# A change to a kernel

A Trainium2 kernel in Tile. Each change is traced through the code before it is run; then its result is given, and at the end why.

## The kernel

This version passes the check below. Parts that the changes do not touch are left out, as marked.

~~~python
from contextlib import ExitStack
import concourse.bass as bass
import concourse.tile as tile
from concourse import mybir
from concourse.masks import make_identity
from concourse._compat import with_exitstack
F32 = mybir.dt.float32
U32 = mybir.dt.uint32
AF = mybir.ActivationFunctionType
ALU = mybir.AluOpType
AX = mybir.AxisListType
PSUM = bass.MemoryType.PSUM
DRAM = bass.MemoryType.DRAM
P = 128
EPS = 1e-5
BLK = 16
def _layernorm(nc, small, src, dst, mhalf):
    st = small.tile([P, 6], F32, tag="st", name="st")
    nc.vector.bn_stats(st, src)
    mv = small.tile([P, 2], F32, tag="mv", name="mv")
    nc.vector.bn_aggr(mv, st)
    ve = small.tile([P, 1], F32, tag="ve", name="ve")
    nc.vector.tensor_scalar(ve, mv[:, 1:2], EPS, None, ALU.add)
    rstd = small.tile([P, 1], F32, tag="rstd", name="rstd")
    nc.gpsimd.tensor_tensor(rstd, ve, mhalf, ALU.pow)
    nc.vector.tensor_scalar(dst, src, mv[:, 0:1], rstd, ALU.subtract, ALU.mult)
def _clamp_gate(nc, pool, out, src, mul):
    sgn = pool.tile([P, src.shape[-1]], F32, tag="sgn", name="sgn")
    nc.vector.tensor_scalar(sgn, src, 0.0, 2.0 * mul, ALU.is_ge, ALU.mult)
    mag = pool.tile([P, src.shape[-1]], F32, tag="mag", name="mag")
    nc.scalar.activation(mag, src, AF.Abs)
    nc.vector.tensor_scalar(mag, mag, 0.25, None, ALU.max)
    nc.vector.scalar_tensor_tensor(out, sgn, mul, mag, ALU.subtract, ALU.mult)
def _fp4_steps(nc, work, small, src, dst, n, slope0, first):
    nb = n // BLK
    blocks = lambda t: t.rearrange("p (b k) -> p b k", k=BLK)
    spread = lambda t: t.unsqueeze(2).to_broadcast([P, nb, BLK])
    magic = float(2**21 + 1)
    t = {}
    def scales():
        am = small.tile([P, nb], F32, tag="am", name="am")
        nc.vector.tensor_reduce(am, blocks(src), AX.X, ALU.max, apply_absolute_value=True)
        sc = t["sc"] = small.tile([P, nb], F32, tag="sc", name="sc")
        nc.vector.tensor_scalar(sc, am, 1.0 / 6.0, 1e-12, ALU.mult, ALU.max)
        rs = small.tile([P, nb], F32, tag="rs", name="rs")
        nc.vector.reciprocal(rs, sc)
        xn = t["xn"] = work.tile([P, n], F32, tag="xn", name="xn")
        first.tensor_tensor(blocks(xn), blocks(src), spread(rs), ALU.mult)
    def leads():
        a = t["a"] = work.tile([P, n], F32, tag="a", name="a")
        nc.scalar.activation(a, t["xn"], AF.Abs)
        e = t["e"] = work.tile([P, n], F32, tag="e", name="e")
        nc.scalar.activation(e, a, AF.Identity, bias=slope0, scale=2.2)
    def rounds():
        a, e, xn = t.pop("a"), t.pop("e"), t["xn"]
        nc.vector.scalar_tensor_tensor(e, a, 2.0, e, ALU.add, ALU.max)
        nc.vector.tensor_scalar(e.bitcast(U32), e.bitcast(U32), 0xFFE00000, None, ALU.bitwise_and)
        nc.vector.scalar_tensor_tensor(xn, e, magic, xn, ALU.mult, ALU.add)
        nc.vector.scalar_tensor_tensor(xn, e, -magic, xn, ALU.mult, ALU.add)
    def values():
        xn = t.pop("xn")
        to = xn if dst is None else dst
        nc.gpsimd.tensor_tensor(blocks(to), blocks(xn), spread(t.pop("sc")), ALU.mult)
        return to
    return scales, leads, rounds, values
def _fp4(*args):
    for step in _fp4_steps(*args):
        step()
@with_exitstack
def mamba_then_fp4_ffn(
    ctx: ExitStack,
    tc: tile.TileContext,
    x: bass.AP,
# ... lines 74 to 87 left out
):
    nc = tc.nc
    L, DM = x.shape
    DI = w_outT.shape[0]
    FF = w_gate.shape[0]
    NS = a_log.shape[2]
    RK = w_dtT.shape[0]
    NK = DM // P
    ND = DI // P
    NF = FF // P
    T = 512
    NJ = T // P
    NC = L // T
    NH = 4
    DH = ND // NH
    GN = 2
    NG = NS // GN
    glob = ctx.enter_context(tc.tile_pool(name="glob", bufs=1))
    dram = ctx.enter_context(tc.tile_pool(name="dram", bufs=1, space=DRAM))
    small = ctx.enter_context(tc.tile_pool(name="small", bufs=4))
    ident = glob.tile([P, P], F32, tag="ident", name="ident")
    make_identity(nc, ident)
    mhalf = glob.tile([P, 1], F32, tag="mhalf", name="mhalf")
    nc.gpsimd.memset(mhalf, -0.5)
    eps = glob.tile([P, 1], F32, tag="eps", name="eps")
    nc.gpsimd.memset(eps, EPS)
    slope0 = glob.tile([P, 1], F32, tag="slope0", name="slope0")
    nc.gpsimd.memset(slope0, -1.72)
    sc = glob.tile([P, NK], F32, tag="silu_c", name="silu_c")
    mo = [dram.tile([T, DM], F32, tag=f"mo_{k}", name=f"mo_{k}") for k in range(NC)]
    wqs = {
        key: dram.tile([P, a, b], F32, tag=f"wq_{key}", name=f"wq_{key}")
        for key, a, b in (("g", NK, FF), ("u", NK, FF))
    }
    rows = dram.tile([3, DM], F32, tag="rows", name="rows")
    with ExitStack() as ma:
        wp = ma.enter_context(tc.tile_pool(name="wa", bufs=1))
        xp = ma.enter_context(tc.tile_pool(name="xp", bufs=3))
        xcp = ma.enter_context(tc.tile_pool(name="xcp", bufs=2 * ND + 4))
        zp = ma.enter_context(tc.tile_pool(name="zp", bufs=2))
        w_o = wp.tile([P, ND, DM], F32, tag="w_o", name="w_o")
        cw = wp.tile([P, ND, 4], F32, tag="cw", name="cw")
        bdt = wp.tile([P, ND], F32, tag="bdt", name="bdt")
        dsk = wp.tile([P, ND], F32, tag="dsk", name="dsk")
        na = wp.tile([P, ND, NS], F32, tag="na", name="na")
        state = wp.tile([P, ND, NS], F32, tag="state", name="state")
        tail = wp.tile([P, ND, 3], F32, tag="tail", name="tail")
        sa = wp.tile([P, NK], F32, tag="sa", name="sa")
        ca1 = wp.tile([P, NK], F32, tag="ca1", name="ca1")
        wi = ma.enter_context(tc.tile_pool(name="wi", bufs=1))
        w_in = wi.tile([P, NK, 2 * DI], F32, tag="w_in", name="w_in")
        w_xp = wi.tile([P, ND, RK + 2 * NS], F32, tag="w_xp", name="w_xp")
        w_dt = wi.tile([RK, DI], F32, tag="w_dt", name="w_dt")
        s1 = ma.enter_context(tc.tile_pool(name="s1", bufs=1))
        s2 = ma.enter_context(tc.tile_pool(name="s2", bufs=2))
        scr = ma.enter_context(tc.tile_pool(name="scr", bufs=2, space=DRAM))
        SLOT_S = NG * DH
        SLOT_C = NH * SLOT_S
        NSLOT = NC * SLOT_C
        hT, xcs, bcd, dbcs, deltas, dus, zs, ys, bct, xts, pend = ({} for _ in range(11))
        events = {}
        BEGIN, MID, GAP, END = range(4)
        def at(slot, moment, fn, *args):
            events.setdefault((slot, moment), []).append((fn, args))
        def run(slot, moment):
            for fn, args in events.pop((slot, moment), ()):
                fn(*args)
        pools = {}
        def run_all(slot):
            for moment in range(4):
                run(slot, moment)
        def mm_tile(name):
            return pools["mm"].tile([P, T], F32, tag="mm", name=name)
        def cv_tile(name):
            return pools["cv"].tile([P, T], F32, tag="cv", name=name)
        def load_x(k, j):
            xt = xp.tile([P, DM], F32, tag="x", name=f"x_{k}_{j}")
            nc.sync.dma_start(xt, x[k * T + j * P : k * T + (j + 1) * P, :])
            xts["n", k, j] = xt
        def norm_sum(k, j):
            xt = xts["n", k, j]
            su = small.tile([P, 1], F32, tag="su", name="su")
            nc.scalar.activation(xt, xt, AF.Copy, accum_out=su)
            nm = small.tile([P, 1], F32, tag="nm", name="nm")
            nc.scalar.activation(nm, su, AF.Copy, scale=-1.0 / DM)
            pend["nm", k, j] = nm
        def norm_var(k, j):
            xt, nm = xts["n", k, j], pend["nm", k, j]
            xh = s1.tile([P, DM], F32, tag="xh", name=f"xh_{k}_{j}")
            ss = small.tile([P, 1], F32, tag="ss", name="ss")
            nc.scalar.activation(xh, xt, AF.Square, bias=nm, accum_out=ss)
            ve = small.tile([P, 1], F32, tag="ve", name="ve")
            nc.scalar.activation(ve, ss, AF.Identity, bias=eps, scale=1.0 / DM)
            pend["ve", k, j] = ve
            pend["xh", k, j] = xh
        def norm_rstd(k, j):
            rstd = small.tile([P, 1], F32, tag="rstd", name="rstd")
            nc.gpsimd.tensor_tensor(rstd, pend.pop(("ve", k, j)), mhalf, ALU.pow)
            pend["rstd", k, j] = rstd
        def norm_x(k, j):
            nm, rstd = pend.pop(("nm", k, j)), pend.pop(("rstd", k, j))
            off = small.tile([P, 1], F32, tag="off", name="off")
            nc.scalar.activation(off, nm, AF.Copy, scale=rstd)
            nc.scalar.activation(
                pend["xh", k, j], xts.pop(("n", k, j)), AF.Identity, bias=off, scale=rstd
            )
        def norm_t(k, j):
            if j == 0:
                hT[k] = s2.tile([P, NK, T], F32, tag="hT", name=f"hT_{k}")
            xh = pend.pop(("xh", k, j))
            pt = cv_tile(f"pt_{k}_{j}")
            for f in range(NK):
                nc.tensor.transpose(pt[:, f * P : (f + 1) * P], xh[:, f * P : (f + 1) * P], ident)
            pend["pt", k, j] = pt
        def norm_out(k, j):
            pt = pend.pop(("pt", k, j))
            for f in range(NK):
                nc.scalar.activation(
                    hT[k][:, f, j * P : (j + 1) * P], pt[:, f * P : (f + 1) * P],
                    AF.Identity, bias=sa[:, f : f + 1], scale=ca1[:, f : f + 1],
                )
        def in_proj(k, o, ps):
            for f in range(NK):
                nc.tensor.matmul(
                    ps, lhsT=w_in[:, f, o : o + P], rhs=hT[k][:, f, :],
                    start=(f == 0), stop=(f == NK - 1),
                )
        def conv_mm(k, d):
            v = cv_tile(f"cv_{k}_{d}")
            in_proj(k, d * P, v)
            pend["v", k, d] = v
        def conv_diag(k, d):
            taps = s1.tile([P, 4, P], F32, tag="taps", name=f"taps_{k}_{d}")
            for i in range(4):
                nc.scalar.activation(taps[:, i, :], ident, AF.Copy, scale=cw[:, d, i : i + 1])
            pend["taps", k, d] = taps
        def conv_raw(k, d):
            v = pend["v", k, d]
            raw = s2.tile([P, T + 3], F32, tag="raw", name=f"raw_{k}_{d}")
            nc.scalar.activation(raw[:, 3 : T + 3], v, AF.Copy)
            nc.scalar.activation(raw[:, 0:3], tail[:, d, :], AF.Copy)
            nc.scalar.activation(tail[:, d, :], v[:, T - 3 : T], AF.Copy)
            pend["raw", k, d] = raw
        def conv_taps(k, d):
            v, raw, taps = pend["v", k, d], pend["raw", k, d], pend.pop(("taps", k, d))
            for i in range(4):
                nc.tensor.matmul(
                    v, lhsT=taps[:, i, :], rhs=raw[:, i : i + T], start=(i == 0), stop=(i == 3)
                )
        def conv_act(k, d):
            nc.scalar.activation(pend["raw", k, d][:, 0:T], pend["v", k, d], AF.Tanh)
        def conv_out(k, d):
            v, raw = pend.pop(("v", k, d)), pend.pop(("raw", k, d))
            xc = xcp.tile([P, T], F32, tag="xc", name=f"xc_{k}_{d}")
            nc.vector.scalar_tensor_tensor(xc, raw[:, 0:T], 1.0, v, ALU.add, ALU.mult)
            xcs[k, d] = xc
        def x_proj(k, half):
            if half == 0:
                pend["pb", k] = mm_tile(f"pb_{k}")
            pb = pend["pb", k]
            for d in range(half * (ND // 2), (half + 1) * (ND // 2)):
                nc.tensor.matmul(
                    pb[: RK + 2 * NS, :], lhsT=w_xp[:, d, :], rhs=xcs[k, d],
                    start=(d == 0), stop=(d == ND - 1),
                )
        def x_proj_0(k, _):
            x_proj(k, 0)
        def x_proj_1(k, _):
            x_proj(k, 1)
        def x_proj_out(k, _=None):
            pb = pend.pop(("pb", k))
            dbc = s1.tile([RK + 2 * NS, T], F32, tag="dbc", name=f"dbc_{k}")
            nc.scalar.activation(dbc, pb[: RK + 2 * NS, :], AF.Copy)
            bc = scr.tile([2 * NS, T], F32, tag="bc", name=f"bc_{k}")
            nc.sync.dma_start(bc, dbc[RK:, :])
            dbcs[k], bcd[k] = dbc, bc
        def prep_mm(k, h):
            for i in range(DH):
                d = h * DH + i
                pd = mm_tile(f"pd_{k}_{d}") if i % 2 else cv_tile(f"pd_{k}_{d}")
                nc.tensor.matmul(
                    pd, lhsT=w_dt[:, d * P : (d + 1) * P], rhs=dbcs[k][:RK, :], start=True, stop=True
                )
                pend["pd", k, d] = pd
        def prep(k, h):
            delta = s2.tile([P, DH, T], F32, tag="delta", name=f"delta_{k}_{h}")
            for i in range(DH):
                d = h * DH + i
                nc.scalar.activation(
                    delta[:, i, :], pend.pop(("pd", k, d)), AF.Softplus, bias=bdt[:, d : d + 1]
                )
            deltas[k, h] = delta
        def make_du(k, d):
            h, i = divmod(d, DH)
            du = pools["du"].tile([P, T], F32, tag="du", name=f"du_{k}_{h}_{i}")
            nc.gpsimd.tensor_tensor(du, deltas[k, h][:, i, :], xcs[k, h * DH + i], ALU.mult)
            dus[k, h, i] = du
        def z_mm(k, m):
            h, j = m // 2, m % 2 * 2
            pz = mm_tile(f"pz_{k}_{h}_{j}").rearrange("p (b n) -> p b n", b=2)
            o = DI + h * DH * P
            for b in range(2):
                t0 = (j + b) * P
                for f in range(NK):
                    nc.tensor.matmul(
                        pz[:, b, :], lhsT=hT[k][:, f, t0 : t0 + P], rhs=w_in[:, f, o : o + DH * P],
                        start=(b == 0 and f == 0), stop=(f == NK - 1), skip_group_check=True,
                    )
            pend["z", k, h, j] = pz
        def z_act(k, m):
            h, j = m // 2, m % 2 * 2
            if j == 0:
                zs[k, h] = zp.tile([P, NJ, DH * P], F32, tag="z", name=f"z_{k}_{h}")
            nc.scalar.activation(zs[k, h][:, j : j + 2, :], pend["z", k, h, j], AF.Tanh, scale=0.5)
        def z_out(k, m):
            h, j = m // 2, m % 2 * 2
            z = zs[k, h][:, j : j + 2, :]
            nc.vector.scalar_tensor_tensor(z, z, 1.0, pend.pop(("z", k, h, j)), ALU.add, ALU.mult)
        def skip_act(k, d):
            dx = s1.tile([P, T], F32, tag="dx", name=f"dx_{k}_{d}")
            nc.scalar.activation(dx, xcs[k, d], AF.Copy, scale=dsk[:, d : d + 1])
            pend["dx", k, d] = dx
        def add_y(k, h, i, src, start, stop):
            y = ys[k, h]
            for j in range(NJ):
                nc.tensor.matmul(
                    y[:, j, i * P : (i + 1) * P], lhsT=src[:, j * P : (j + 1) * P], rhs=ident,
                    start=start and j % 2 == 0, stop=stop, is_transpose=True, skip_group_check=True,
                )
        def skip(k, d):
            h, i = divmod(d, DH)
            add_y(k, h, i, pend.pop(("dx", k, d)), False, False)
        def gate(k, m):
            h, j = m // 2, m % 2 * 2
            z = zs[k, h][:, j : j + 2, :]
            nc.vector.tensor_tensor(z, z, ys[k, h][:, j : j + 2, :], ALU.mult)
        def gate_t(k, d):
            h, i = divmod(d, DH)
            pg = mm_tile(f"pgt_{k}_{h}_{i}")
            for j in range(NJ):
                nc.tensor.transpose(
                    pg[:, j * P : (j + 1) * P], zs[k, h][:, j, i * P : (i + 1) * P], ident
                )
            pend["pg", k, h, i] = pg
        def gate_out(k, d):
            h, i = divmod(d, DH)
            nc.scalar.activation(xcs[k, h * DH + i], pend.pop(("pg", k, h, i)), AF.Copy)
        def out_mm(k, j, half):
            if half == 0:
                pend["po", k, j] = mm_tile(f"po_{k}_{j}")
            for d in range(half * (ND // 2), (half + 1) * (ND // 2)):
                nc.tensor.matmul(
                    pend["po", k, j], lhsT=xcs[k, d][:, j * P : (j + 1) * P], rhs=w_o[:, d, :],
                    start=(d == 0), stop=(d == ND - 1),
                )
        def out_0(k, j):
            out_mm(k, j, 0)
        def out_1(k, j):
            out_mm(k, j, 1)
        def out_keep(k, j):
            po = xp.tile([P, DM], F32, tag="x", name=f"po_{k}_{j}")
            nc.scalar.activation(po, pend.pop(("po", k, j)), AF.Copy)
            nc.sync.dma_start(mo[k][j * P : (j + 1) * P, :], po)
        FAR = (1, 3, 5, 9, 11, 13)
        LATER = (7, 7, 5, 10, 5, 16, 6, 3, 11, 8, 8, 8, 7, 9, 3, 3)
        def where(slot):
            k, r = divmod(slot, SLOT_C)
            h, r = divmod(r, SLOT_S)
            g, i = divmod(r, DH)
            return k, h, g, i
        def load_bc(n):
            k, h, g, _ = where(n * DH)
            for b, pool in enumerate((pools["b"], pools["c"])):
                t = pool.tile([P, GN, T], F32, tag="bc", name=f"bc{b}_{n}")
                src = bcd[k][b * NS + g * GN : b * NS + (g + 1) * GN, :]
                nc.sync.dma_start(t, src.partition_broadcast(P))
                bct[n, b] = t
        def make_db(slot):
            k, h, g, i = where(slot)
            db = pools["db"].tile([P, GN, T], F32, tag="db", name=f"db_{slot}")
            nc.gpsimd.tensor_tensor(
                db, bct[slot // DH, 0], dus[k, h, i].unsqueeze(1).to_broadcast([P, GN, T]), ALU.mult
            )
            pend["db", slot] = db
        def make_da(slot, q):
            k, h, g, i = where(slot)
            d, n = h * DH + i, g * GN + q
            if q == 0:
                pend["da", slot] = pools["da"].tile([P, GN, T], F32, tag="da", name=f"da_{slot}")
            nc.scalar.activation(
                pend["da", slot][:, q, :], deltas[k, h][:, i, :], AF.Exp, scale=na[:, d, n : n + 1]
            )
        def add_up(slot, hc):
            k, h, g, i = where(slot)
            if g == 0 and i == 0:
                ys[k, h] = pools["y"].tile([P, NJ, DH * P], F32, tag="y", name=f"y_{k}_{h}")
            for q in range(GN):
                add_y(k, h, i, hc[:, q, :], g == 0 and i == 0 and q == 0, g == NG - 1 and q == GN - 1)
        def unit(slot):
            k, h, g, i = where(slot)
            d = h * DH + i
            r = slot % SLOT_S
            far = r in FAR
            db = pend.pop(("db", slot))
            da = hs = pend.pop(("da", slot))
            to = pools["h"].tile([P, GN, T], F32, tag="hp", name=f"hp_{slot}") if far else hs
            if ("carry", slot - 1) in pend:
                nc.scalar.activation(*pend.pop(("carry", slot - 1)), AF.Copy)
            for q in range(GN):
                n = g * GN + q
                nc.vector.tensor_tensor_scan(
                    to[:, q, :], da[:, q, :], db[:, q, :], state[:, d, n : n + 1],
                    ALU.mult, ALU.add,
                )
            if slot + 1 < NSLOT:
                make_da(slot + 1, 0)
            carry = state[:, d, g * GN : (g + 1) * GN]
            run(slot, MID)
            if slot + 1 < NSLOT:
                make_da(slot + 1, 1)
            run(slot, GAP)
            if slot + 2 < NSLOT:
                make_db(slot + 2)
            c_rows = bct[slot // DH, 1]
            if far:
                nc.gpsimd.tensor_copy(carry, to[:, :, T - 1])
                nc.gpsimd.tensor_tensor(to, to, c_rows, ALU.mult)
                add = slot, to
            else:
                hc = pools["h"].tile([P, GN, T], F32, tag="hc", name=f"hc_{slot}")
                if r + 1 in FAR:
                    pend["carry", slot] = carry, hs[:, :, T - 1]
                else:
                    nc.vector.tensor_copy(carry, hs[:, :, T - 1])
                nc.vector.tensor_tensor(hc, hs, c_rows, ALU.mult)
                add = slot, hc
            if LATER[r] < 4:
                add_up(*add)
            else:
                at(slot + LATER[r] // 4, LATER[r] % 4, add_up, *add)
            if i == DH - 1:
                del bct[slot // DH, 0], bct[slot // DH, 1]
            run(slot, END)
        TABLE = {
# ... lines 432 to 471 left out
        steps = {
            "norm": (load_x, norm_sum, norm_var, norm_rstd, norm_x, norm_t, norm_out),
            "conv": (conv_mm, conv_raw, conv_diag, conv_taps, conv_act, conv_out),
            "x_proj": (x_proj_0, x_proj_1, x_proj_out),
            "prep": (prep_mm, prep),
            "du": (make_du,),
# ... lines 478 to 497 left out
        with tc.tile_pool(name="modp", bufs=1, side="right") as mp, tc.tile_pool(
            name="rawp", bufs=3, side="right"
        ) as rp, tc.tile_pool(name="qp", bufs=2, side="right") as qp, tc.tile_pool(
            name="xnp", bufs=3, side="right"
        ) as xnp, tc.tile_pool(name="qsm", bufs=3, side="right") as qsm, tc.tile_pool(
            name="p1", bufs=1, space=PSUM
        ) as p1, tc.tile_pool(name="p2", bufs=2, space=PSUM) as p2, tc.tile_pool(
            name="p3", bufs=3, space=PSUM
        ) as p3:
            pools.update(mm=p2, cv=p3)
            halves = {}
            def on(h, fn, *args):
                halves.setdefault(h, []).append((fn, args))
            class Work:
                @staticmethod
                def tile(shape, dtype, tag, name):
                    full = (xnp if tag == "xn" else qp).tile([P, 2 * DM], dtype, tag=tag, name=name)
                    return full[:, : shape[1]]
            cc = mp.tile([P, NK], F32, tag="cc", name="cc")
# ... lines 517 to 522 left out
            def fetch(m):
                if m >= len(items):
                    return
                _, src, r, nr = items[m]
                raw = rp.tile([P, 2 * DM], F32, tag="raw", name=f"wraw_{m}")[:, : nr * DM]
                nc.sync.dma_start(
                    raw.rearrange("p (b n) -> p b n", b=nr),
                    src[r * P : (r + nr) * P, :].rearrange("(b p) n -> p b n", p=P),
                )
                state_of[m] = _fp4_steps(
                    nc, Work, qsm, raw, None, raw.shape[1], slope0, nc.gpsimd
                )
            def step(m, n):
                state_of[m, n] = state_of[m][n]()
            def turn(m):
                q = state_of.pop((m, 3))
                state_of[m, "pt"] = pts = []
                for b in range(items[m][3]):
                    pt = p2.tile([P, NK, P], F32, tag="pt", name=f"pt_{m}_{b}")
                    for f in range(NK):
                        o = b * DM + f * P
                        nc.tensor.transpose(pt[:, f, :], q[:, o : o + P], ident)
                    pts.append(pt)
            def keep(m):
                key, _, r, _ = items[m]
                for b, pt in enumerate(state_of.pop((m, "pt"))):
                    wt = qp.tile([P, NK, P], F32, tag="wt", name=f"wt_{m}_{b}")
                    nc.scalar.activation(wt, pt, AF.Copy)
                    nc.sync.dma_start(wqs[key][:, :, (r + b) * P : (r + b + 1) * P], wt)
            gates = {}
            def mod_fetch(idx, b):
                wm = mp.tile([P, 2, DM], F32, tag="wm", name=f"wm_{idx}_{b}")
                nc.sync.dma_start(
                    wm,
                    wmod[b * 2 * P : (b + 1) * 2 * P, idx * DM : (idx + 1) * DM].rearrange(
                        "(k p) n -> p k n", p=P
                    ),
                )
                state_of["mod"] = wm
            def mod_mm(idx, b):
                wm = state_of.pop("mod")
                if b == 0:
                    gates[idx] = mm_tile(f"mod_{idx}")
                for k in range(2):
                    nc.tensor.matmul(
                        gates[idx], lhsT=scb[:, 2 * b + k, :], rhs=wm[:, k, :],
                        start=(b == 0 and k == 0), stop=(b == 1 and k == 1),
                    )
            def mod_row(idx):
                row = mp.tile([P, DM], F32, tag="row", name=f"row{idx}")[0:1, :]
                nc.vector.tensor_scalar(row, gates.pop(idx)[0:1, :], float(idx - 3), None, ALU.add)
                nc.sync.dma_start(rows[idx - 3 : idx - 2, :], row)
            def gate_row():
                nc.sync.dma_start(rows[2:3, :], gates["b"][0:1, :])
            def mod_gate(idx, key, mul):
                gates[key] = mp.tile([P, DM], F32, tag={"a": "gate", "b": "row"}[key], name=f"gate_{key}")
                _clamp_gate(nc, mp, gates[key], gates.pop(idx), mul)
            def gate_wo(d):
                nc.gpsimd.tensor_tensor(w_o[:, d, :], w_o[:, d, :], gates["a"], ALU.mult)
            wm = [w_o[:, idx * NK : (idx + 1) * NK, :] for idx in range(2)]
            pc2 = p1.tile([P, 2, NK], F32, tag="pc", name="pc")
            def shift_scale(idx):
                pc = pc2[:, idx, :]
                for f in range(NK):
                    for k in range(NK):
                        nc.tensor.matmul(
                            pc[:, f : f + 1], lhsT=wm[idx][:, k, f * P : (f + 1) * P],
                            rhs=sc[:, k : k + 1], start=(k == 0), stop=(k == NK - 1),
                        )
            def shift_scale_out():
                nc.vector.tensor_copy(sa, pc2[:, 0, :])
                nc.vector.tensor_scalar(ca1, pc2[:, 1, :], 1.0, None, ALU.add)
            def load_wm(idx):
                nc.sync.dma_start(
                    wm[idx], wmod[:, idx * DM : (idx + 1) * DM].rearrange("(k p) n -> p k n", p=P)
                )
            def load_wo():
                nc.sync.dma_start(w_o, w_outT.rearrange("(k p) n -> p k n", p=P))
            def load_rest():
                nc.sync.dma_start(w_xp, w_xpT.rearrange("(k p) n -> p k n", p=P))
                nc.sync.dma_start(w_dt, w_dtT)
                nc.sync.dma_start(bdt, b_dt)
                nc.sync.dma_start(dsk, d_skip)
            def load_z():
                nc.sync.dma_start(
                    w_in[:, :, DI:], w_inT[:, DI:].rearrange("(k p) n -> p k n", p=P)
                )
            def neg_a():
                nc.vector.tensor_scalar(cw, cw, 0.5, None, ALU.mult)
                nc.scalar.activation(na, na, AF.Exp)
                nc.vector.tensor_scalar(na, na, -1.0, None, ALU.mult)
            load_x(0, 0)
            load_wm(0)
# ... lines 616 to 618 left out
            fetch(0)
            nc.sync.dma_start(w_in[:, :, :DI], w_inT[:, :DI].rearrange("(k p) n -> p k n", p=P))
            nc.sync.dma_start(cw, w_conv)
            fetch(1)
            nc.sync.dma_start(na, a_log)
            th = mp.tile([P, NK], F32, tag="th", name="th")
            nc.scalar.activation(th, cc, AF.Tanh, scale=0.5)
            nc.vector.tensor_scalar(cc, cc, 0.5, None, ALU.mult)
            nc.vector.scalar_tensor_tensor(sc, th, 1.0, cc, ALU.add, ALU.mult)
            nc.gpsimd.memset(state, 0.0)
            nc.gpsimd.memset(tail, 0.0)
            norm_sum(0, 0)
            norm_var(0, 0)
# ... lines 632 to 634 left out
            scb = mp.tile([P, NK, P], F32, tag="scb", name="scb")
            nc.vector.tensor_copy(scb, sc.unsqueeze(2).to_broadcast([P, NK, P]))
            NI = len(items)
            for m in range(NI):
                on(2 * m, fetch, m + 2)
                on(2 * m, step, m, 0)
                on(2 * m + 1, step, m, 1)
                on(2 * m + 3, step, m, 2)
                on(2 * m + 4, step, m, 3)
                on(2 * m + 5, turn, m)
                on(2 * m + 6, keep, m)
            for j in range(1, NJ):
                for fn in (norm_sum, norm_var, norm_rstd, norm_x):
                    on(j - 1, fn, 0, j)
                on(j - 1, norm_t, 0, j) if j < NJ - 1 else on(6, norm_t, 0, j)
            on(0, load_x, 0, NJ - 1)
            on(0, shift_scale, 0)
            on(1, shift_scale, 1)
            on(4, neg_a)
            on(4, shift_scale_out)
            for j in range(NJ):
                on(5 if j < NJ - 1 else 6, norm_out, 0, j)
            on(7, load_wo)
            on(8, load_rest)
# ... lines 659 to 669 left out
            on(29, x_proj_out, 0)
            for n, idx in enumerate((2, 5, 3, 4)):
                h = 8 + 6 * n
                for b in range(2):
# ... lines 674 to 682 left out
            for slot in range(-21, -4):
                on(max(12, 33 + slot) if slot < -6 else 30, run_all, slot)
            for h in range(max(halves) + 1):
                for fn, args in halves.pop(h, ()):
                    fn(*args)
        own = dict(reuse_waits="tile")
        with ExitStack() as sa_:
            for name, bufs in (("du", 2 * DH), ("b", 3), ("c", 3), ("db", 3), ("h", 2)):
                pools[name] = sa_.enter_context(
                    tc.tile_pool(name=f"{name}p", bufs=bufs, side="right", **own)
                )
            for name, bufs in (("mm", 1), ("y", 1), ("cv", 1)):
                pools[name] = ma.enter_context(
                    tc.tile_pool(name=f"p{name}", bufs=bufs, space=PSUM, **own)
                )
            pools["da"] = sa_.enter_context(tc.tile_pool(name="pda", bufs=2, space=PSUM, **own))
            last = max(events)[0]
            for slot in range(-4, NSLOT):
                run(slot, BEGIN)
                if slot == -4:
# ... lines 703 to 709 left out
                if slot >= 0:
                    if slot % DH == 0 and slot // DH + 2 < NSLOT // DH:
                        load_bc(slot // DH + 2)
                    unit(slot)
                else:
                    for moment in (MID, GAP, END):
                        run(slot, moment)
        order.close()
        wq = ctx.enter_context(tc.tile_pool(name="wq", bufs=1, side="right", **own))
        wg = wq.tile([P, NK, FF], F32, tag="wg", name="wg")
        wu = wq.tile([P, NK, FF], F32, tag="wu", name="wu")
        sb = wq.tile([P, DM], F32, tag="sb", name="sb")
        cb1 = wq.tile([P, DM], F32, tag="cb1", name="cb1")
        NCH = [(o, min(512, FF - o)) for o in range(0, FF, 512)]
        nc.sync.dma_start(sb, rows[0:1, :].partition_broadcast(P))
        nc.sync.dma_start(cb1, rows[1:2, :].partition_broadcast(P))
        for o, w in NCH:
            for t, key in ((wg, "g"), (wu, "u")):
                nc.sync.dma_start(t[:, :, o : o + w], wqs[key][:, :, o : o + w])
        def normed(t, io, work, small_work, dst):
            xt = io.tile([P, DM], F32, tag="x1", name=f"x1_{t}")
            nc.sync.dma_start(xt, mo[t // NJ][t % NJ * P : (t % NJ + 1) * P, :])
            h2 = work.tile([P, DM], F32, tag="h2", name=f"h2_{t}")
            nc.sync.dma_start(h2, x[t * P : (t + 1) * P, :])
            nc.gpsimd.tensor_tensor(xt, xt, h2, ALU.add)
            _layernorm(nc, small, xt, h2, mhalf)
            nc.gpsimd.tensor_tensor(h2, h2, cb1, ALU.mult)
            nc.gpsimd.tensor_tensor(h2, h2, sb, ALU.add)
            *steps, values = _fp4_steps(nc, work, small_work, h2, dst, DM, slope0, nc.vector)
            for step in steps:
                step()
            return xt, values()
        hd = ctx.enter_context(tc.tile_pool(name="hd", bufs=1, side="right", **own))
        nxt = normed(0, hd, hd, hd, None)
        for slot in range(NSLOT, last + 1):
            run_all(slot)
    with ExitStack() as fa:
        wq2 = fa.enter_context(tc.tile_pool(name="wq2", bufs=1, **own))
        wd = wq2.tile([P, NF, DM], F32, tag="wd", name="wd")
        gb = wq2.tile([P, DM], F32, tag="gb", name="gb")
        nc.sync.dma_start(gb, rows[2:3, :].partition_broadcast(P))
        wide = fa.enter_context(tc.tile_pool(name="wide", bufs=2, **own))
        work = fa.enter_context(tc.tile_pool(name="fwork", bufs=2, **own))
        fsm = fa.enter_context(tc.tile_pool(name="fsm", bufs=3, **own))
        io = fa.enter_context(tc.tile_pool(name="fio", bufs=NK + 1, **own))
        pdn = fa.enter_context(tc.tile_pool(name="pdn", bufs=2, space=PSUM, **own))
        pgu = fa.enter_context(tc.tile_pool(name="pgu", bufs=2, space=PSUM, **own))
        ptp = fa.enter_context(tc.tile_pool(name="ptp", bufs=2, space=PSUM, **own))
        def transposed(src, nblk, put):
            for b0 in range(0, nblk, 4):
                nb = min(4, nblk - b0)
                pt = ptp.tile([P, 4, P], F32, tag="mm", name="pt")
                for b in range(nb):
                    nc.tensor.transpose(pt[:, b, :], src[:, (b0 + b) * P : (b0 + b + 1) * P], ident)
                put(b0, nb, pt)
        def quantize_down(r):
            raw = wide.tile([P, FF], F32, tag="wraw", name=f"wraw_{r}")
            nc.sync.dma_start(raw, w_down[r * P : (r + 1) * P, :])
            _fp4(nc, work, fsm, raw, raw, FF, slope0, nc.vector)
            return raw
        def turn_down(r, q):
            transposed(q, NF, lambda b0, nb, pt: nc.vector.tensor_tensor(
                wd[:, b0 : b0 + nb, r * P : (r + 1) * P], pt[:, :nb, :],
                gb[:, r * P : (r + 1) * P].unsqueeze(1).to_broadcast([P, nb, P]), ALU.mult))
        NT = L // P
        def head(t):
            q = work.tile([P, DM], F32, tag="xq", name=f"xq_{t}")
            return normed(t, io, work, fsm, q)
        def up(t, q):
            qT = work.tile([P, NK, P], F32, tag="xqT", name=f"xqT_{t}")
            transposed(q, NK, lambda b0, nb, pt: nc.scalar.activation(
                qT[:, b0 : b0 + nb, :], pt[:, :nb, :], AF.Copy))
            hb = wide.tile([P, FF], F32, tag="h", name=f"h_{t}")
            for o, w in NCH:
                pg = pgu.tile([P, 512], F32, tag="pg", name=f"pg_{t}_{o}")
                pu = pgu.tile([P, 512], F32, tag="pu", name=f"pu_{t}_{o}")
                for ps, wt in ((pg, wg), (pu, wu)):
                    for k in range(NK):
                        nc.tensor.matmul(
                            ps[:, :w], lhsT=qT[:, k, :], rhs=wt[:, k, o : o + w],
                            start=(k == 0), stop=(k == NK - 1),
                        )
                g = wide.tile([P, 512], F32, tag="g", name=f"g_{t}_{o}")
                nc.scalar.activation(g[:, :w], pg[:, :w], AF.Silu)
                nc.vector.tensor_tensor(hb[:, o : o + w], g[:, :w], pu[:, :w], ALU.mult)
            hq = wide.tile([P, FF], F32, tag="q", name=f"hq_{t}", bufs=NK + 1)
            _fp4(nc, work, fsm, hb, hq, FF, slope0, nc.vector)
            return hq
        def down(t, xt, hq):
            hT = wide.tile([P, NF, P], F32, tag="hqT", name=f"hqT_{t}")
            transposed(hq, NF, lambda b0, nb, pt: nc.scalar.activation(
                hT[:, b0 : b0 + nb, :], pt[:, :nb, :], AF.Copy))
            po = pdn.tile([P, DM], F32, tag="po", name=f"po2_{t}")
            for f in range(NF):
                nc.tensor.matmul(
                    po, lhsT=hT[:, f, :], rhs=wd[:, f, :], start=(f == 0), stop=(f == NF - 1)
                )
            nc.vector.tensor_tensor(xt, xt, po, ALU.add)
            nc.sync.dma_start(out[t * P : (t + 1) * P, :], xt)
        late, rows_d = [], {}
        for t in range(NT):
            xt, q = nxt
            if t + 1 < NT:
                nxt = head(t + 1)
            late.append((t, xt, up(t, q)))
            if t < NK:
                rows_d[t] = quantize_down(t)
            if 0 < t <= NK:
                turn_down(t - 1, rows_d.pop(t - 1))
            if t >= NK:
                for _ in range(min(2, len(late) - 1)):
                    down(*late.pop(0))
        for args in late:
            down(*args)
def kernel(**inputs):
    import numpy as _np
    import concourse.bacc as _bacc
    import concourse.tile as _tile
    from concourse import mybir as _mybir
    from concourse.bass_utils import run_bass_kernel_spmd as _run
    a = {k[3:]: _np.asarray(v) for k, v in inputs.items()}
    x = a["attn_x"]
    cols = lambda v: v.reshape((-1, 128) + v.shape[1:]).swapaxes(0, 1)
    laid = {
        "x": x[0],
        "w_inT": a["attn_W_in"].T,
        "w_conv": cols(a["attn_W_conv"][:, 0, :]),
        "w_xpT": a["attn_W_xproj"].T,
        "w_dtT": a["attn_W_dt"].T,
        "b_dt": cols(a["attn_b_dt"]),
        "a_log": cols(a["attn_A_log"]),
        "d_skip": cols(a["attn_D"]),
        "w_outT": a["attn_W_out"].T,
        "w_gate": a["ffn_w_gate"],
        "w_up": a["ffn_w_up"],
        "w_down": a["ffn_w_down"],
        "c": cols(a["c"][0]),
        "wmod": a["wmod"],
    }
    nc = _bacc.Bacc("TRN2", target_bir_lowering=False, num_devices=1)
    arrays, args = {}, []
    for name, v in laid.items():
        v = _np.ascontiguousarray(v)
        arrays[f"in_{name}_dram"] = v
        args.append(nc.dram_tensor(f"in_{name}_dram", v.shape, _mybir.dt.from_np(v.dtype), kind="ExternalInput").ap())
    args.append(nc.dram_tensor("out_0_dram", laid["x"].shape, _mybir.dt.from_np(_np.dtype("float32")), kind="ExternalOutput").ap())
    with _tile.TileContext(nc) as tc:
        mamba_then_fp4_ffn(tc, *args)
    r = _run(nc, [arrays], core_ids=[0])
    return r.results[0]["out_0_dram"].reshape(x.shape)
~~~

## The check

Each version is built for the chip and then run in the instruction-level simulator with its race detector on. The run must end, and the outputs must be finite and agree with the reference within bounds. A version can fail by a data race, a semaphore race, a deadlock, NaN or inf, wrong values, a read of memory that it has not written, or a refusal by the build. The simulator fills memory that was never written with NaN and refuses most reads of bytes that still belong to an earlier tile. Tile gives a tile its slot at its first write; tiles of one tag take their slots in the order in which the code first writes them, while other ready work may be reordered; a deadlock over slots is found when the kernel is built.

## Change 1, to the kernel above

~~~diff
--- before.py
+++ after.py
@@ -31,7 +31,7 @@
     nc.scalar.activation(mag, src, AF.Abs)
     nc.vector.tensor_scalar(mag, mag, 0.25, None, ALU.max)
     nc.vector.scalar_tensor_tensor(out, sgn, mul, mag, ALU.subtract, ALU.mult)
-def _fp4_steps(nc, work, small, src, dst, n, slope0, first):
+def _fp4_steps(nc, work, small, src, dst, n, slope0, first, mul=None):
     nb = n // BLK
     blocks = lambda t: t.rearrange("p (b k) -> p b k", k=BLK)
     spread = lambda t: t.unsqueeze(2).to_broadcast([P, nb, BLK])
@@ -44,6 +44,8 @@
         nc.vector.tensor_scalar(sc, am, 1.0 / 6.0, 1e-12, ALU.mult, ALU.max)
         rs = small.tile([P, nb], F32, tag="rs", name="rs")
         nc.vector.reciprocal(rs, sc)
+        if mul is not None:
+            nc.vector.tensor_scalar(sc, sc, mul, None, ALU.mult)
         xn = t["xn"] = work.tile([P, n], F32, tag="xn", name="xn")
         first.tensor_tensor(blocks(xn), blocks(src), spread(rs), ALU.mult)
     def leads():
@@ -347,7 +349,8 @@
         def out_keep(k, j):
             po = xp.tile([P, DM], F32, tag="x", name=f"po_{k}_{j}")
             nc.scalar.activation(po, pend.pop(("po", k, j)), AF.Copy)
-            nc.sync.dma_start(mo[k][j * P : (j + 1) * P, :], po)
+            queue = nc.scalar if k == NC - 1 else nc.sync
+            queue.dma_start(mo[k][j * P : (j + 1) * P, :], po)
         FAR = (1, 3, 5, 9, 11, 13)
         LATER = (7, 7, 5, 10, 5, 16, 6, 3, 11, 8, 8, 8, 7, 9, 3, 3)
         def where(slot):
@@ -714,47 +717,57 @@
                 else:
                     for moment in (MID, GAP, END):
                         run(slot, moment)
+        for slot in range(NSLOT, last + 1):
+            run_all(slot)
         order.close()
-        wq = ctx.enter_context(tc.tile_pool(name="wq", bufs=1, side="right", **own))
+    with ExitStack() as fa:
+        def pool(name, bufs, **kw):
+            return fa.enter_context(tc.tile_pool(name=name, bufs=bufs, **own, **kw))
+        FPB = 3
+        PARTS = [(f, min(FPB, NF - f)) for f in range(0, NF, FPB)]
+        wq2 = pool("wq2", 1)
+        wd = wq2.tile([P, NF, DM], F32, tag="wd", name="wd")
+        gc = wq2.tile([P, NK], F32, tag="gc", name="gc")
+        hTp = pool("hTp", len(PARTS) + 1)
+        wide = pool("wide", 1)
+        work = pool("fwork", 1)
+        io = pool("fio", 2 * NJ + 2)
+        xqp = pool("xqp", 2)
+        fsm = pool("fsm", 2)
+        wq = pool("wq", 1, side="right")
+        pdn = pool("pdn", 2, space=PSUM)
+        pgu = pool("pgu", 2, space=PSUM)
+        ptp = pool("ptp", 2, space=PSUM)
         wg = wq.tile([P, NK, FF], F32, tag="wg", name="wg")
         wu = wq.tile([P, NK, FF], F32, tag="wu", name="wu")
         sb = wq.tile([P, DM], F32, tag="sb", name="sb")
         cb1 = wq.tile([P, DM], F32, tag="cb1", name="cb1")
-        NCH = [(o, min(512, FF - o)) for o in range(0, FF, 512)]
-        nc.sync.dma_start(sb, rows[0:1, :].partition_broadcast(P))
-        nc.sync.dma_start(cb1, rows[1:2, :].partition_broadcast(P))
-        for o, w in NCH:
-            for t, key in ((wg, "g"), (wu, "u")):
-                nc.sync.dma_start(t[:, :, o : o + w], wqs[key][:, :, o : o + w])
-        def normed(t, io, work, small_work, dst):
+        class Wide:
+            def __init__(self, pool, n, two):
+                self.pool, self.n, self.two = pool, n, two
+            def tile(self, shape, dtype, tag, name):
+                bufs = 2 if tag in self.two else 1
+                t = self.pool.tile([P, self.n], dtype, tag=tag, name=name, bufs=bufs)
+                return t[:, : shape[1]]
+        rows_work = Wide(wide, FPB * T, ("xn",))
+        head_work = Wide(work, DM, ("xn", "e"))
+        xts2, xqT, hTs, todo = {}, {}, {}, []
+        def load(t):
             xt = io.tile([P, DM], F32, tag="x1", name=f"x1_{t}")
             nc.sync.dma_start(xt, mo[t // NJ][t % NJ * P : (t % NJ + 1) * P, :])
-            h2 = work.tile([P, DM], F32, tag="h2", name=f"h2_{t}")
+            h2 = work.tile([P, DM], F32, tag="h2", name=f"h2_{t}", bufs=2)
             nc.sync.dma_start(h2, x[t * P : (t + 1) * P, :])
+            xts2[t] = xt, h2
+        def head(t):
+            xt, h2 = xts2[t]
             nc.gpsimd.tensor_tensor(xt, xt, h2, ALU.add)
             _layernorm(nc, small, xt, h2, mhalf)
             nc.gpsimd.tensor_tensor(h2, h2, cb1, ALU.mult)
             nc.gpsimd.tensor_tensor(h2, h2, sb, ALU.add)
-            *steps, values = _fp4_steps(nc, work, small_work, h2, dst, DM, slope0, nc.vector)
+            *steps, values = _fp4_steps(nc, head_work, fsm, h2, None, DM, slope0, nc.vector)
             for step in steps:
                 step()
-            return xt, values()
-        hd = ctx.enter_context(tc.tile_pool(name="hd", bufs=1, side="right", **own))
-        nxt = normed(0, hd, hd, hd, None)
-        for slot in range(NSLOT, last + 1):
-            run_all(slot)
-    with ExitStack() as fa:
-        wq2 = fa.enter_context(tc.tile_pool(name="wq2", bufs=1, **own))
-        wd = wq2.tile([P, NF, DM], F32, tag="wd", name="wd")
-        gb = wq2.tile([P, DM], F32, tag="gb", name="gb")
-        nc.sync.dma_start(gb, rows[2:3, :].partition_broadcast(P))
-        wide = fa.enter_context(tc.tile_pool(name="wide", bufs=2, **own))
-        work = fa.enter_context(tc.tile_pool(name="fwork", bufs=2, **own))
-        fsm = fa.enter_context(tc.tile_pool(name="fsm", bufs=3, **own))
-        io = fa.enter_context(tc.tile_pool(name="fio", bufs=NK + 1, **own))
-        pdn = fa.enter_context(tc.tile_pool(name="pdn", bufs=2, space=PSUM, **own))
-        pgu = fa.enter_context(tc.tile_pool(name="pgu", bufs=2, space=PSUM, **own))
-        ptp = fa.enter_context(tc.tile_pool(name="ptp", bufs=2, space=PSUM, **own))
+            xts2[t] = xt, values()
         def transposed(src, nblk, put):
             for b0 in range(0, nblk, 4):
                 nb = min(4, nblk - b0)
@@ -762,65 +775,98 @@
                 for b in range(nb):
                     nc.tensor.transpose(pt[:, b, :], src[:, (b0 + b) * P : (b0 + b + 1) * P], ident)
                 put(b0, nb, pt)
+        def turn(t):
+            n, j = divmod(t, NJ)
+            if j == 0:
+                xqT[n] = xqp.tile([P, NK, T], F32, tag="xqT", name=f"xqT_{n}")
+            xt, q = xts2[t]
+            transposed(q, NK, lambda b0, nb, pt: nc.scalar.activation(
+                xqT[n][:, b0 : b0 + nb, j * P : (j + 1) * P], pt[:, :nb, :], AF.Copy))
+            xts2[t] = xt
         def quantize_down(r):
             raw = wide.tile([P, FF], F32, tag="wraw", name=f"wraw_{r}")
             nc.sync.dma_start(raw, w_down[r * P : (r + 1) * P, :])
-            _fp4(nc, work, fsm, raw, raw, FF, slope0, nc.vector)
-            return raw
-        def turn_down(r, q):
-            transposed(q, NF, lambda b0, nb, pt: nc.vector.tensor_tensor(
-                wd[:, b0 : b0 + nb, r * P : (r + 1) * P], pt[:, :nb, :],
-                gb[:, r * P : (r + 1) * P].unsqueeze(1).to_broadcast([P, nb, P]), ALU.mult))
-        NT = L // P
-        def head(t):
-            q = work.tile([P, DM], F32, tag="xq", name=f"xq_{t}")
-            return normed(t, io, work, fsm, q)
-        def up(t, q):
-            qT = work.tile([P, NK, P], F32, tag="xqT", name=f"xqT_{t}")
-            transposed(q, NK, lambda b0, nb, pt: nc.scalar.activation(
-                qT[:, b0 : b0 + nb, :], pt[:, :nb, :], AF.Copy))
-            hb = wide.tile([P, FF], F32, tag="h", name=f"h_{t}")
-            for o, w in NCH:
-                pg = pgu.tile([P, 512], F32, tag="pg", name=f"pg_{t}_{o}")
-                pu = pgu.tile([P, 512], F32, tag="pu", name=f"pu_{t}_{o}")
-                for ps, wt in ((pg, wg), (pu, wu)):
-                    for k in range(NK):
-                        nc.tensor.matmul(
-                            ps[:, :w], lhsT=qT[:, k, :], rhs=wt[:, k, o : o + w],
-                            start=(k == 0), stop=(k == NK - 1),
-                        )
-                g = wide.tile([P, 512], F32, tag="g", name=f"g_{t}_{o}")
-                nc.scalar.activation(g[:, :w], pg[:, :w], AF.Silu)
-                nc.vector.tensor_tensor(hb[:, o : o + w], g[:, :w], pu[:, :w], ALU.mult)
-            hq = wide.tile([P, FF], F32, tag="q", name=f"hq_{t}", bufs=NK + 1)
-            _fp4(nc, work, fsm, hb, hq, FF, slope0, nc.vector)
-            return hq
-        def down(t, xt, hq):
-            hT = wide.tile([P, NF, P], F32, tag="hqT", name=f"hqT_{t}")
-            transposed(hq, NF, lambda b0, nb, pt: nc.scalar.activation(
-                hT[:, b0 : b0 + nb, :], pt[:, :nb, :], AF.Copy))
+            *steps, values = _fp4_steps(
+                nc, rows_work, fsm, raw, None, FF, slope0, nc.gpsimd, gc[:, r : r + 1]
+            )
+            for step in steps:
+                step()
+            transposed(values(), NF, lambda b0, nb, pt: nc.scalar.activation(
+                wd[:, b0 : b0 + nb, r * P : (r + 1) * P], pt[:, :nb, :], AF.Copy))
+        def up(n, f, ht, i):
+            pg = pgu.tile([P, T], F32, tag="pg", name=f"pg_{n}_{f}")
+            pu = pgu.tile([P, T], F32, tag="pu", name=f"pu_{n}_{f}")
+            for ps, wt in ((pg, wg), (pu, wu)):
+                for k in range(NK):
+                    nc.tensor.matmul(
+                        ps, lhsT=wt[:, k, f * P : (f + 1) * P], rhs=xqT[n][:, k, :],
+                        start=(k == 0), stop=(k == NK - 1),
+                    )
+            g = wide.tile([P, T], F32, tag="g", name=f"g_{n}_{f}", bufs=3)
+            nc.scalar.activation(g, pg, AF.Silu)
+            nc.vector.tensor_tensor(g, g, pu, ALU.mult)
+            nc.vector.transpose(ht[:, i * T : (i + 1) * T], g)
+        def quantize(n, c, ht):
+            w = PARTS[c][1] * T
+            *steps, values = _fp4_steps(nc, rows_work, fsm, ht[:, :w], None, w, slope0, nc.vector)
+            def back():
+                xn = values()
+                hT = hTs[n, c] = hTp.tile([P, FPB * T], F32, tag="hT", name=f"hT_{n}_{c}")
+                nc.vector.transpose(hT[:, :w], xn)
+            return [*steps, back]
+        def down(n, j):
+            t = n * NJ + j
             po = pdn.tile([P, DM], F32, tag="po", name=f"po2_{t}")
-            for f in range(NF):
-                nc.tensor.matmul(
-                    po, lhsT=hT[:, f, :], rhs=wd[:, f, :], start=(f == 0), stop=(f == NF - 1)
-                )
+            for c, (f0, nb) in enumerate(PARTS):
+                for i in range(nb):
+                    o = i * T + j * P
+                    nc.tensor.matmul(
+                        po, lhsT=hTs[n, c][:, o : o + P], rhs=wd[:, f0 + i, :],
+                        start=(f0 + i == 0), stop=(f0 + i == NF - 1),
+                    )
+            xt = xts2.pop(t)
             nc.vector.tensor_tensor(xt, xt, po, ALU.add)
             nc.sync.dma_start(out[t * P : (t + 1) * P, :], xt)
-        late, rows_d = [], {}
-        for t in range(NT):
-            xt, q = nxt
-            if t + 1 < NT:
-                nxt = head(t + 1)
-            late.append((t, xt, up(t, q)))
-            if t < NK:
-                rows_d[t] = quantize_down(t)
-            if 0 < t <= NK:
-                turn_down(t - 1, rows_d.pop(t - 1))
-            if t >= NK:
-                for _ in range(min(2, len(late) - 1)):
-                    down(*late.pop(0))
-        for args in late:
-            down(*args)
+        nc.sync.dma_start(sb, rows[0:1, :].partition_broadcast(P))
+        nc.sync.dma_start(cb1, rows[1:2, :].partition_broadcast(P))
+        for t in range(NJ):
+            load(t)
+            head(t)
+        for f0, nb in PARTS:
+            for t, key in ((wg, "g"), (wu, "u")):
+                cols = slice(f0 * P, (f0 + nb) * P)
+                nc.sync.dma_start(t[:, :, cols], wqs[key][:, :, cols])
+        nc.sync.dma_start(gc, rows[2:3, :].rearrange("o (r p) -> p (o r)", p=P))
+        for t in range(NJ):
+            turn(t)
+        NQ = L // T
+        for n in range(NQ):
+            for c, (f0, nb) in enumerate(PARTS):
+                ht = wide.tile([P, FPB * T], F32, tag="ht", name=f"ht_{n}_{c}", bufs=2)
+                for i in range(nb):
+                    up(n, f0 + i, ht, i)
+                    for step in todo[: 2 if i == nb - 1 else 1]:
+                        step()
+                    del todo[: 2 if i == nb - 1 else 1]
+                todo += quantize(n, c, ht)
+                if n == 0:
+                    quantize_down(c)
+                if n + 1 < NQ and c < 2:
+                    for j in (2 * c, 2 * c + 1):
+                        load((n + 1) * NJ + j)
+                        head((n + 1) * NJ + j)
+                if n + 1 < NQ and c >= 2:
+                    for j in (2 * c - 4, 2 * c - 3):
+                        turn((n + 1) * NJ + j)
+                if n > 0 and c == 0:
+                    while todo and len(todo) > 4:
+                        todo.pop(0)()
+                    for j in range(NJ):
+                        down(n - 1, j)
+        for step in todo:
+            step()
+        for j in range(NJ):
+            down(NQ - 1, j)
 def kernel(**inputs):
     import numpy as _np
     import concourse.bacc as _bacc
~~~

### Trace

1. Hunks in order.
 - `_fp4_steps` gains `mul`, an in-place scaling of `sc` after `rs`.
 - `out_keep` puts the last chunk's store on the `nc.scalar` queue.
 - The tail `run_all` moves before `order.close()`. The FFN pools are rebuilt: `fsm` 2, `xqp` 2, `wide` 1, `fwork` 1 with per-tag `bufs`, `io` 10, `hTp` len(PARTS)+1, and three PSUM pools of 2.
 - `normed` splits into `load` and `head`, and `turn` takes over the transposes of q from `up`.
 - `quantize_down` folds the gate in through `gc`.
 - `up` makes a transposed product, `quantize` is queued in `todo`, and `down` reads `hTs`.

2. Sizes. `out_keep` copies a `[P, T]` tile into `[P, DM]`, so DM = 512 and NK = 4. `quantize_down(c)` must cover four rows with c over PARTS, so PARTS has four entries and NF is 10 to 12. The values of FF and L are not printed. `LATER` has 16 entries, indexed by r.

3. Does `mul` spoil the rounding? `nc.vector.reciprocal(rs, sc)` precedes the in-place multiply, so xn is scaled by the ungated reciprocal and only `values` sees the gate. `gc[:, r : r + 1]` is one value per partition, and in `quantize_down` a partition is a DM row. That equals the former multiply by `gb` along wd's free columns, to rounding. The `[P, 1]` operand is legal on VectorE.

4. Is `gc` filled properly? `rows[2:3, :].rearrange("o (r p) -> p (o r)", p=P)` gives element r*128+p at `[p, r]`, shape `[128, 4]`. Its last dimension steps 128 elements, which is one descriptor per element: slow, 512 of them, far below 65,535 per engine. `rows` row 2 comes from `gate_row`, whose scheduling line is left out but belonged to the passing code.

5. Does the transposed FFN keep the quantization blocks? In `up`, lhsT is `[dm, ff]` and rhs `[dm, 512 tokens]`, so pg is `[ff, token]` and fills one 2 KiB bank. The Trainium skill's VectorE page says the Vector transpose works in independent 32×32 blocks. So partition 32a+b, column 32c+d of `ht` holds ff 32a+d of token 32c+b. Sixteen adjacent columns are sixteen adjacent ff of one token, which is the required block. `back` applies the same transpose and restores `[ff, token]`. In `down`, `o = i * T + j * P` picks 128 tokens, and wd row f0+i matches. The layout is sound.

6. PSUM: pdn 2, pgu tags pg and pu at 2 each, ptp 2, which makes 8 banks. It fits exactly, after `ma` has closed.

7. SBUF for NF = 11, bytes per partition: wg and wu 45056, sb and cb1 4096, wd 22528, hTp 5×6144 = 30720, wide 6×6144 + 5632 + 3×2048 = 48640 (a, e, two xn, two ht, wraw, g), fwork 7×2048 = 14336, io 20480, xqp 16384, fsm 2×3×384 = 2304. The sum is 204544 of about 212992; ident and the small tiles add under 2 KiB. NF = 12 adds 6656 and would be tight, but FF is not printed, so the total is not final.

8. `todo` with NF = 11. At (0,0) nothing is queued. Parts 1 and 2 run 1+1+2 = 4 steps, finishing the previous part. Part 3 has two ups and runs 3 steps, leaving `back` of part 2. At n = 1, c = 0 four steps run, then `while todo and len(todo) > 4` finishes part 3 before `down(0, j)`. All four `hTs` exist by then.

9. Does the opening `head` loop block? `head_work` allows two `xn` slots, and `values` returns xn as q, held until `turn`. head(0) and head(1) fill both. head(2)'s xn needs turn(0), which is written later. turn(0)'s `pt` is the first tile of ptp's "mm" tag and needs only head(0) and `ident`, so it is ready and may go ahead. `fsm` holds sc and rs of heads 2 and 3 meanwhile, but turn(0) uses neither. This place frees itself.

10. Does the steady loop free itself likewise? Take n = 0 with a second chunk present (NQ ≥ 2). Code order:
 - c = 0: q(0,0) queued, `quantize_down(0)`, head(4), head(5). Both head xn slots are now held until turn(4) and turn(5).
 - c = 1: q(0,0) runs, `quantize_down(1)`, head(6), head(7).
 - c = 2: the ups run the four steps of q(0,1), then `quantize_down(2)`, then turn(4), turn(5).

11. head(6) runs `scales`: am, sc and rs are written in `fsm`, then `xn` needs a slot and has none. head(7) takes the second sc and second rs, and its xn stands behind head(6)'s. A head's sc stays live until `values`, and its rs until the xn write, so both fsm slots of "sc" and "rs" are held by heads 6 and 7.

12. The next sc in code order is that of q(0,1), from `small.tile([P, nb], F32, tag="sc", ...)` with small = `fsm`, because `quantize` and `quantize_down` also pass `fsm`. It finds no slot. `quantize_down(2)` comes after it in that tag and so cannot get its sc either, hence not its `values`, hence not its transposes.

13. Can turn(4) overtake, as turn(0) did? Its inputs are ready: q of head(4) is complete and `xqT[1]` has a free second slot. But `transposed` takes `ptp.tile(..., tag="mm", ...)`, and the `pt` tiles of `quantize_down(2)` are written earlier in the code under the same tag. First writes within a tag follow code order, so turn(4) waits for `quantize_down(2)`, although ptp may have a slot free.

14. The circle: head(6) xn → release by turn(4) or turn(5) → their pt after the pt of `quantize_down(2)` → its sc after that of q(0,1) → release of an sc by head(6) or head(7) → head(6) xn. Reordering other work opens no edge, nor does taking slots from a free pool, since both sc slots and both xn slots are really live.

15. Does the circle need anything unseen? Only NQ ≥ 2. L is not printed, but the per-chunk carry (`tail`, `state`) and `mo` over NC point to several chunks. With NQ = 1 no head runs inside the loop.

16. Remaining places. The scalar-queue store of `out_keep` keeps its dependency through the tiles; Tile supplies the wait before `load` reads `mo`. `xts2.pop(t)` in `down` follows `xts2[t] = xt` in `turn`. io's 10 slots cover eight live x1 tiles plus two.

17. Weighing: arithmetic, layout, banks and the NF = 11 space all close. The slot cycle in steps 10 to 14 is independent of schedule and would be found at build, before any simulation. The forecast is a deadlock over the `fsm` "sc", `fwork` "xn" and `ptp` "mm" slots; the residual doubt is the unseen L and the builder's ordering.

Verdict before the run: it deadlocks (chance of passing: 14 in 100).

### Result

The version deadlocked.

~~~text
DeadlockException: Deadlock detected!
Tile x1_10_31373 (needed by I-31374, InstDMACopy from kernel.py::757) is waiting for a slot of tag 'x1' of pool 'fio' (bufs=10); all of that tag's slots are held by x1_0_30441, x1_1_30474, x1_2_30507, x1_3_30540, x1_4_30687, x1_5_30720, x1_6_30852, x1_7_30885, x1_8_31186, x1_9_31219.
Tile h2_8_31188 (needed by I-31189, InstDMACopy from kernel.py::759) is waiting for a slot of tag 'h2' of pool 'fwork' (bufs=2); all of that tag's slots are held by h2_6_30854, h2_7_30887.
Tile wraw_3_31075 (needed by I-31076, InstDMACopy from kernel.py::788) is waiting for a slot of tag 'wraw' of pool 'wide' (bufs=1); all of that tag's slots are held by wraw_2_30980.
Tile xn_30874 (needed by I-30875, InstTensorTensor from kernel.py::50) is waiting for a slot of tag 'xn' (without tag= or offset=, a tile's tag is its name) of pool 'fwork' (bufs=2); all of that tag's slots are held by xn_30709, xn_30742.
Tile sc_30935 (needed by I-30936, InstTensorScalarPtr from kernel.py::44) is waiting for a slot of tag 'sc' (without tag= or offset=, a tile's tag is its name) of pool 'fsm' (bufs=2); all of that tag's slots are held by sc_30870, sc_30903.
Tile am_31045 (needed by I-31046, InstTensorReduce from kernel.py::42) is waiting for a slot of tag 'am' (without tag= or offset=, a tile's tag is its name) of pool 'fsm' (bufs=2); all of that tag's slots are held by am_30933, am_30982.
Tile ht_0_3_31030 (needed by I-31044, InstStreamTranspose from kernel.py::808) is waiting for a slot of tag 'ht' of pool 'wide' (bufs=2); all of that tag's slots are held by ht_0_1_30753, ht_0_2_30918.
If the tiles on a line above must be live at the same time, raise bufs= for their tag or give some of them another tag.
  line 902, in kernel: with _tile.TileContext(nc) as tc:
~~~

## Trying a fix

Step 14 found this circle. xn_30874 is head(6)'s, behind xn_30709 and xn_30742 of heads 4 and 5; sc_30935 is q(0,1)'s, behind sc_30870 and sc_30903 of heads 6 and 7. Writing turn(4) and turn(5) before head(6) cuts it without extra slots.

~~~diff
--- before.py
+++ after.py
@@ -852,11 +852,11 @@
                 if n == 0:
                     quantize_down(c)
+                if n + 1 < NQ and 1 <= c <= 2:
+                    for j in (2 * c - 2, 2 * c - 1):
+                        turn((n + 1) * NJ + j)
                 if n + 1 < NQ and c < 2:
                     for j in (2 * c, 2 * c + 1):
                         load((n + 1) * NJ + j)
                         head((n + 1) * NJ + j)
-                if n + 1 < NQ and c >= 2:
-                    for j in (2 * c - 4, 2 * c - 3):
-                        turn((n + 1) * NJ + j)
                 if n > 0 and c == 0:
                     while todo and len(todo) > 4:
~~~

At c = 1 the turns of the first two heads now precede the next two, so in the loop every wait for an xn, sc or pt slot points back in code order. xqT[n + 1] starts one part earlier, but its slot last served chunk n - 1, whose ups are finished. Ten x1 slots still suffice and SBUF does not grow. The remaining risk is a value or race fault that the deadlock hid, since nothing was simulated. Chance of passing: 80 in 100.

The patched version passed the check.

The pass confirms that the order of `turn` and `head` was the fault and that no second one lay behind it in the check; the patched version was not run on a chip. The patch cures the circle. No pool grows and the look-ahead of the heads stays. The opening loop still writes heads 2 and 3 before `turn(0)`; it clears because no `ptp` tile stands between, and a `turn(t)` after each `head(t)` would write each release before the wait that needs it.

## Why change 1 failed

The deciding rule is the stated check's: first writes within a tag follow code order, while other ready work may be reordered. With `dst` None, `values` returns xn itself, so a head's work slot is freed only by its `turn`. In the kernel before the change, every `head(t)` passed a separate 'xq' tile as `dst`, so xn was free after `values`; `up(t, q)` was written before `head(t + 2)`, and `fsm` had three buffers.

On a chip. The build stops while the instructions are being ordered, so no program exists and nothing reaches a chip.

The trace in hindsight. The verdict before the run was right. Steps 10 to 14 decided it. The message confirms the xn and sc holders; the `ptp` edge has no line of its own there and remains an inference from the tag rule. The sum of step 7 (204544 bytes) and the `todo` count of step 8 recount correctly for NF = 11. Step 15's doubt closes: `x1_10` belongs to a third chunk, so NQ is at least 3. Step 7's space doubt closes through the patched version, which keeps every pool and passes. Step 9 holds too: heads 4 and 5 got xn slots, so the opening loop had freed itself. Steps 2, 7 and 15 rested on the unprinted FF and L.

To carry over. When a rewrite returns a work tile as its result, find where its last reader is written, and check that no tile first written before that reader, in any tag the reader shares, waits, directly or through other tiles, for a slot held by work waiting for that result's slot.
